# A change to a kernel

A Trainium2 kernel in raw Bass. Each change is traced through the code before it is run; then its result is given, and at the end why.

## The inputs

From the reference program:

~~~python
kernel_name = 'mk_gnn_resnorm_d1_gnn_r32_455fe7'
~~~

The reference program's inputs, by name, type and shape:

~~~text
x: float32 [3125, 128]
src: int32 [53125]
dst: int32 [53125]
L0_gnn_W1: float32 [128, 256]
L0_gnn_as1: float32 [4, 64]
L0_gnn_ad1: float32 [4, 64]
L0_gnn_b1: float32 [256]
L0_gnn_s1W: float32 [128, 256]
L0_gnn_s1b: float32 [256]
L0_gnn_W2: float32 [256, 256]
L0_gnn_as2: float32 [4, 64]
L0_gnn_ad2: float32 [4, 64]
L0_gnn_b2: float32 [256]
L0_gnn_s2W: float32 [256, 256]
L0_gnn_s2b: float32 [256]
L0_gnn_W3: float32 [256, 768]
L0_gnn_as3: float32 [6, 128]
L0_gnn_ad3: float32 [6, 128]
L0_gnn_b3: float32 [128]
L0_gnn_s3W: float32 [256, 128]
L0_gnn_s3b: float32 [128]
~~~

## The kernel

This version passes the check below. Parts that the changes do not touch are left out, as marked.

~~~python
from contextlib import ExitStack
import numpy as np
import concourse.bass as bass
from concourse import mybir
F32 = mybir.dt.float32
I32 = mybir.dt.int32
ALU = mybir.AluOpType
ACT = mybir.ActivationFunctionType
AX = mybir.AxisListType
P = 128
N = 3125
NB = -(-N // P)
NP = NB * P
E = 53125
# ... lines 15 to 17 left out
W = 32
GT = P // W
BN = W - 1
CUTS = 544
CG = 68
# ... lines 23 to 27 left out
NODES = 125
BLKS = N // NODES
TB = 18
ETILES = BLKS * TB
PAIRS_B = TB // 2
PW = 21
EXT = 48
RUN = 2 * EXT + P
CB = 5
CR = CB * TB
NCH = BLKS // CB
GB = TB // 6
# ... lines 40 to 46 stand in the diff
LEADW = ZW - 4 * PW
MEM = 53180
class Dense:
    def __init__(self, number, D, H, C):
        self.number, self.D, self.H, self.C = number, D, H, C
        self.ND = D // P
        self.HC = H * C
# ... lines 54 to 57 left out
DENSE = [Dense(0, 128, 4, 64), Dense(1, 256, 4, 64), Dense(2, 256, 6, 128)]
# ... lines 59 to 85 left out
def general_path(nc, mem, ps, sem, entered, x, src, dst, params, out):
    taken = [0]
    def sb(name, shape, dt=F32):
        size = int(np.prod(shape[1:]))
        a = mem[0:shape[0], taken[0]:taken[0] + size]
        taken[0] += size
        assert taken[0] <= MEM, taken[0]
        if dt is I32:
            a = a.bitcast(I32)
        if len(shape) == 3:
            a = a.rearrange("p (a b) -> p a b", b=shape[2])
        return a
# ... lines 98 to 112 left out
    ident = sb("ident", [P, P])
    iota = sb("iota", [P, W])
    spare = sb("spare", [1, 50], I32)
    ones = sb("ones", [1, P])
# ... lines 117 to 153 left out
    xT = carve([P, 2, 256])
# ... lines 155 to 173 left out
    def onehots_of(l, par):
        at = 2 * GT * l.H * W + par * l.CT * W
# ... lines 176 to 179 left out
    def ab(l, par):
        if l.number == 2 and par == 1:
            return edges[:, 0:1536]
        at = 1792 + par * l.Q * P
# ... lines 184 to 251 left out
    def give_dma(eng, at, *names):
        for k, name in enumerate(names):
            eng.dma_start(spare[0:1, at + 8 * k:at + 8 * k + 8],
                          src[0:8].unsqueeze(0)).then_inc(sem(name), CREDIT[name])
# ... lines 256 to 270 left out
    def pipeline(eng, *stages):
        lags = [lag for lag, _ in stages]
        first, end = -(-max(lags) // 2), (NB + min(lags)) // 2
# ... lines 274 to 291 left out
    ACT_LAG, DVE_LAG = 1, 2
# ... lines 293 to 310 left out
    def cut_sp(sp):
# ... lines 312 to 316 left out
        sp.dma_start(joins_d.unsqueeze(0), cut4[:, 2:4, :]).then_inc(sem("cut_out"), 16)
        sp.wait_ge(sem("cut_out"), 32)
        sp.wait_ge(sem("cut_ready"), 1)
    def cut_pool(pool):
        pool.wait_ge(sem("vectors"), 10)
        pool.iota(boundI, pattern=[[0, 1]], base=BN, channel_multiplier=BN).then_inc(sem("cut_iota"), 1)
        pool.iota(listI, pattern=[[1, TILES]], base=0, channel_multiplier=0).then_inc(sem("cut_iota"), 1)
        pool.iota(numI, pattern=[[CG, NG8]], base=0, channel_multiplier=1).then_inc(sem("cut_iota"), 1)
# ... lines 325 to 333 left out
    def cut_pe(pe):
        pe.wait_ge(sem("cut_first"), 1)
        nc.tensor.matmul(ps[0][:, 0:TILES], lhsT=ones[0:1, :], rhs=firstF, start=True, stop=True).then_inc(sem("cut_spread"), 1)
# ... lines 337 to 339 left out
        for k, (name, rows) in enumerate((("cut_edges", cutD), ("cut_edges", cutS), ("cut_factor", cutF))):
            pe.wait_ge(sem(name), 1)
            for g in range(NG8):
                at = ps[2 + k][:, g * CG:(g + 1) * CG] if g < NG8 - 1 else ps[5 + k][:, 0:CG]
                nc.tensor.transpose(at, rows[:, g, :], ident[0:CG, 0:CG]).then_inc(sem("cut_turned"), 1)
        pe.wait_ge(sem("cut_dst"), 2)
        nc.tensor.matmul(ps[0][:, 0:half], lhsT=ones[0:1, :], rhs=cutE[0:1, 0:half], start=True, stop=True).then_inc(sem("cut_firsts"), 1)
        nc.tensor.matmul(ps[1][:, 0:CG], lhsT=ones[0:1, :], rhs=cutE[0:1, half:CUTS], start=True, stop=True).then_inc(sem("cut_firsts"), 1)
# ... lines 348 to 412 left out
    def general_sync(sp):
# ... lines 414 to 417 left out
        for rows, arr in ((srcR, src), (dstR, dst)):
# ... lines 419 to 422 left out
            sp.dma_start(rows[left // P:left // P + 1, 3, 0:left % P],
                         arr[whole + left // P * P:E].rearrange("(p e) -> p e", p=1)).then_inc(sem("edges_in"), 16)
        sp.wait_ge(sem("nexts_clear"), 1)
        sp.dma_start(nextI[:, 0:3].unsqueeze(2), dst[P:P + 3 * TG * P].rearrange("(g p e) -> p g e", g=3, p=TG)[:, :, 0:1], allow_slow_non_contiguous=True).then_inc(sem("nexts_in"), 16)
        sp.dma_start(nextI[0:TG - 2, 3:4], dst[P * (3 * TG + 1):P * (TILES - 1)].rearrange("(p e) -> p e", e=P)[:, 0:1], allow_slow_non_contiguous=True).then_inc(sem("nexts_in"), 16)
        sp.dma_start(nextI[TG - 2:TG - 1, 3:4], dst[P * (TILES - 1):P * (TILES - 1) + 1].unsqueeze(0), allow_slow_non_contiguous=True).then_inc(sem("nexts_in"), 16)
# ... lines 429 to 443 left out
        sp.dma_start(joins_d[:, 0:TILES].unsqueeze(0), rows4[:, 2:4, :]).then_inc(sem("masks_out"), 16)
        def load_tile_scores(l, c, pair, par):
            first = bases(sp, l, c)
# ... lines 447 to 452 left out
            for t in range(l.CT):
                j = t % GT
                sp.dma_start(bblk[j * W:(j + 1) * W, par, t * l.H:(t + 1) * l.H],
                             dtable[l.number][bass.ds(first[t], W), :]).then_inc(sem(f"bwin{par}"), 16)
# ... lines 457 to 508 left out
                sp.wait_ge(sem("bases_made"), 1)
# ... lines 510 to 537 left out
    def general_gpsimd(pool):
# ... lines 539 to 542 left out
        pool.affine_select(out=ident[:, :], in_=ident[:, :], compare_op=ALU.not_equal, fill=1.0, base=0,
                           pattern=[[-1, P]], channel_multiplier=1).then_inc(sem("ident"), 1)
        pool.iota(iotaI, pattern=[[1, W]], base=0, channel_multiplier=0).then_inc(sem("iota"), 1)
# ... lines 546 to 580 left out
    def general_scalar(act):
# ... lines 582 to 600 left out
        def layers(plan):
            for l in plan:
                s = l.number
                HT = l.HT
                act.wait_ge(sem("bases_made"), 1)
# ... lines 606 to 640 left out
                def chunk(c, pair, par, more):
                    first = bases(act, l, c, ACT_LAG)
# ... lines 643 to 656 left out
                def copy_block(k, pair, par):
                    act.wait_ge(sem("heads_done"), after("heads_done", NB * s + k + 1 - 2))
                    hold(act, "act")
                    nc.scalar.activation(ab(l, par)[:, 0:l.Q * P].rearrange("p (q n) -> p q n", n=P),
                                         sums(l)[:, :, bass.ds(k * P, P)], ACT.Copy).then_inc(sem("sums_copied"), 1)
# ... lines 662 to 674 left out
    def general_tensor(pe):
        entered(pe)
        give(pe, "turned", "turned_used", "summed", "heads_done", "skip_done", "row_scored", "row_turned")
        pe.wait_ge(sem("ident"), 1)
        for k, (name, rows) in enumerate((("dst_float", dstF), ("src_float", srcF), ("factors_made", factR))):
            pe.wait_ge(sem(name), 1)
            for g in range(NG4):
                nc.tensor.transpose(ps[k][:, g * TG:(g + 1) * TG], rows[:, g, :], ident[0:TG, 0:TG]).then_inc(sem("edges_turned"), 1)
        pe.wait_ge(sem("ones"), 1)
        pe.wait_ge(sem("dstE"), 1)
        nc.tensor.matmul(ps[3][:, 0:TILES], lhsT=ones[0:1, :], rhs=dstE[0:1, :], start=True, stop=True).then_inc(sem("firsts"), 1)
        nc.tensor.matmul(ps[6][0:1, 0:TILES], lhsT=ident[:, P - 1:P], rhs=dstE, start=True, stop=True).then_inc(sem("firsts"), 1)
# ... lines 687 to 711 left out
        def layers(plan):
            for l in plan:
                s, H, CT, HT = l.number, l.H, l.CT, l.HT
                rows = g_rows(l)
                def turn(c, par, g):
                    pe.wait_ge(sem("turned_copied"), after("turned_copied", pairs_before(l, c, g)))
                    pe.wait_ge(sem("onehots"), pairs_before(l, c, g) + 1)
                    for k in range(2):
                        nc.tensor.transpose(ps[4][:, k * P:k * P + P], onehots_of(l, par)[:, (g + k) * P:(g + k + 1) * P],
                                            ident[:, :]).then_inc(sem("turned"), 1)
# ... lines 722 to 731 left out
                def score_step(step, c, pair, par):
# ... lines 733 to 739 left out
                    elif step == half + 1:
                        pe.wait_ge(sem("scored"), n + 1)
                        hold(pe, "pe")
                        nc.tensor.transpose(ps[6][0:HT, 0:P], scl[:, 0:HT], ident[:, :]).then_inc(sem("score_turned"), 1)
                    elif step == half + 2:
                        pe.wait_ge(sem("segmax"), n + 1)
                        hold(pe, "pe")
                        nc.tensor.transpose(ps[7][0:1, 0:HT], mseg[0:HT, 0:1], ident[0:HT, 0:HT]).then_inc(sem("ends"), 1)
                        nc.tensor.transpose(ps[7][0:1, 128:128 + HT], mseg[0:HT, P - 1:P], ident[0:HT, 0:HT]).then_inc(sem("ends"), 1)
                    elif step == half + 3:
                        pe.wait_ge(sem("running"), n + 1)
                        nc.tensor.matmul(ps[7][0:HT, 256:257], lhsT=rrow[:, 0:HT], rhs=ones[0:1, 0:1], start=True, stop=True).then_inc(sem("spread"), 1)
                        pe.wait_ge(sem("factor"), n + 1)
                        nc.tensor.matmul(ps[7][:, 384:384 + HT], lhsT=ones[0:1, :], rhs=frow[:, 0:HT], start=True, stop=True).then_inc(sem("spread"), 1)
                    else:
                        pe.wait_ge(sem("wT"), n + 1)
                        hold(pe, "pe")
                        nc.tensor.transpose(ps[6][:, 128:128 + HT], wT[0:HT, :], ident[0:HT, 0:HT]).then_inc(sem("weights_turned"), 1)
# ... lines 758 to 790 left out
                def head_products(k, pair, par):
# ... lines 792 to 794 left out
                    for bank, h0, h1 in halves:
                        for h in range(h0, h1):
                            at = (h - h0) * l.C
# ... lines 798 to 816 left out
    def general_vector(v):
# ... lines 818 to 825 left out
        def score_vectors(layers):
            for l in layers:
                o, a = wofs[l.number], aofs[l.number]
                for k in range(2):
                    for d in range(l.ND):
# ... lines 831 to 833 left out
                        v.tensor_reduce(vvec(l)[:, d, k * l.H:(k + 1) * l.H], prod[:, 0:l.HC].rearrange("p (h c) -> p h c", c=l.C),
                                        axis=AX.X, op=ALU.add).then_inc(sem("vectors"), 1)
# ... lines 836 to 838 left out
        v.memset(ones[:, :], 1.0).then_inc(sem("ones"), 1)
# ... lines 840 to 860 left out
        v.wait_ge(sem("iota"), 1)
# ... lines 862 to 868 left out
        v.tensor_copy(baseI[:, DVE_LAG:DVE_LAG + TILES], dstE[0:1, :]).then_inc(sem("bases_made"), 1)
        v.wait_ge(sem("firsts"), 2)
# ... lines 871 to 891 left out
        def layers(plan):
            for l in plan:
# ... lines 894 to 904 left out
                v.wait_ge(sem("bases_made"), 1)
# ... lines 906 to 910 left out
                def score_step(step, c, pair, par):
# ... lines 912 to 916 left out
                    elif step == half:
# ... lines 918 to 922 left out
                        v.scalar_tensor_tensor(out=scl[:, 0:HT], in0=sc[:, 0:HT], scalar=SLOPE, in1=sc[:, 0:HT],
                                               op0=ALU.mult, op1=ALU.max).then_inc(sem("scored"), 1)
# ... lines 925 to 946 left out
                    elif step == half + 3:
# ... lines 948 to 954 left out
                        v.tensor_tensor(by_head(fdg[0:H, 0:HT]), by_head(fac[0:H, par, 0:HT]),
                                        wide(ident[0:H, 0:H], 2, [H, H, CT]), ALU.mult).then_inc(sem("own_factor"), 1)
                        v.wait_ge(sem("own_factor"), n + 1)
                        v.tensor_reduce(facT[0:H, par, 0:CT], fdg[0:H, 0:HT].rearrange("p (h t) -> p t h", h=H),
                                        axis=AX.X, op=ALU.add).then_inc(sem("head_factor"), 1)
# ... lines 960 to 990 left out
                def chunk(c, pair, par, more):
                    first = bases(v, l, c, DVE_LAG)
# ... lines 993 to 1098 left out
def fast_path(nc, mem, flag, ps, sem, lsem, x, src, dst, params, out):
    at = [0]
    def sb(shape, dt=F32):
        size = int(np.prod(shape[1:]))
        a = mem[0:shape[0], at[0]:at[0] + size]
        at[0] += size
        assert at[0] <= MEM, at[0]
        if dt is I32:
            a = a.bitcast(I32)
        if len(shape) == 3:
            a = a.rearrange("p (a b) -> p a b", b=shape[2])
        return a
# ... lines 1111 to 1117 stand in the diff
    xT = sb([P, 2, N])
    Wt = [sb([P, l.ND, l.HC]) for l in DENSE]
    sWt = [sb([P, l.ND, l.OUT]) for l in DENSE]
    bias = [sb([NODES, 2, l.OUT]) for l in DENSE]
    vv = [sb([P, l.ND, 2 * l.H]) for l in DENSE]
# ... lines 1123 to 1134 stand in the diff
    baseI = sb([1, BLKS * PAIRS_B], I32)
    ident, iotaF, neg21, ones = sb([P, P]), sb([P, P]), sb([P, PW]), sb([P, P])
    m6, ncol = sb([P, 6]), sb([P, 1])
    bd, sc0, scl = sb([GR, GB * 36]), sb([P, 6 * TB]), sb([P, 6 * (TB + 2)])
# ... lines 1139 to 1149 left out
    colI, negI = sb([P, P], I32), sb([P, PW], I32)
    sI, sF = sb([CR, CR], I32), sb([CR, CR])
    rowI, rowF = sb([1, 7 * CR + GR], I32), sb([1, 7 * CR + GR])
    mlow, thr, cnt, cmax, rowix = sb([P, 6]), sb([P, 1]), sb([P, 1]), sb([P, 1]), sb([P, 1], I32)
    inner, startP = sb([P, 1]), sb([P, 1])
    cols, colw = sb([CR, 7]), sb([P, 1])
    offD, offS = sb([CR, NCH], I32), sb([CR, NCH], I32)
    lead = sb([1, LEAD], I32)
    early = [0]
    def scratch(shape, dt=F32):
        a = rbuf[0][0:shape[0], early[0]:early[0] + shape[1]]
# ... lines 1161 to 1167 stand in the diff
    edgeI, edgeF = scratch([BLKS + 1, P], I32), scratch([BLKS + 1, P])
    base, base0, dfirst, lowest, flags = sb([CR, NCH]), sb([CR, NCH]), sb([CR, NCH]), sb([CR, NCH]), sb([P, 2])
# ... lines 1170 to 1176 stand in the diff
    mR = by_chunk(rbuf[1][0:CR, 2240:3365], RUN + 1)
    ne = by_chunk(rbuf[1][0:CR, 3365:4480], RUN - 1)
    sR = by_chunk(wohb[0][0:CR, LEADW:LEADW + 640].bitcast(I32), P)
    sRF, dlR = by_chunk(wohb[0][0:CR, LEADW + 640:LEADW + 1280], P), by_chunk(wohb[0][0:CR, LEADW + 1280:LEADW + 1920], P)
    eqR, fR, dR48 = (by_chunk(wohb[1][0:CR, LEADW + k * 640:LEADW + (k + 1) * 640], P) for k in range(3))
    stage = [stage0, sumb[1][:, 0:512].rearrange("p (k c) -> p k c", k=2),
# ... lines 1183 to 1190 stand in the diff
        return DVE_STEPS.index(name) + 1
    def rows_of(l, B):
        return rbuf[B % 3][:, 0:TB * l.ROW].rearrange("p (t c) -> p t c", c=l.ROW)
    def sums_of(l, B):
# ... lines 1195 to 1197 left out
    def wide_weights(l, B, t):
        end = LEADW + (t + 1) * l.H * PW
        return wohb[B % 2][:, end - ZW:end]
# ... lines 1201 to 1219 left out
            else:
                eng.wait_ge(lsem("evacuated"), q + 1)
    def prepare_sp(sp):
        sp.dma_start(headI[:, 0:415].unsqueeze(2), dst[0:415 * P].rearrange("(a p e) -> a p e", a=1, e=P)[:, :, 0:1],
# ... lines 1224 to 1248 stand in the diff
        for l in DENSE[1:]:
            sp.wait_ge(sem(f"score_weights{l.number}"), 48)
        sp.wait_ge(sem("feats0_out"), 80)
        sp.wait_ge(sem("prep_rows_out"), 32)
    def fast_sp(sp):
        def load_mask(B):
# ... lines 1255 to 1259 left out
            sp.dma_start(mask[B % 2][0:l.HT, :], wide(mask_d[i * TB:(i + 1) * TB, :], 1, [TB, l.H, RUN + 1])).then_inc(lsem(f"mask{B % 2}"), 16)
        def load_locals(B):
# ... lines 1262 to 1266 left out
            for g in range(GB):
                sp.dma_start(dlb[B % 2][:, g, :], wide(dloc_d[i * TB + 6 * g:i * TB + 6 * g + 6, :], 1, [6, PW, P])).then_inc(lsem(f"locals{B % 2}"), 16)
        def store_row(B):
            l, i = placed(B)
            if l.number < 2:
                nxt = DENSE[l.number + 1]
                sp.wait_ge(lsem("row_scores"), 2 * (B + 1))
                sp.dma_start(feats[l.number + 1][i * NODES:(i + 1) * NODES, :], rowb[B % 2][:, 0:nxt.ROW]).then_inc(lsem(f"row_stored{B % 2}"), 16)
# ... lines 1275 to 1283 left out
        sp.wait_ge(sem("prep_rows_out"), 32)
# ... lines 1285 to 1288 left out
        for l in DENSE:
# ... lines 1290 to 1293 left out
            for k, name in enumerate(("b", "sb")):
                sp.dma_start(bias[l.number][:, k, :], w[name].unsqueeze(0).broadcast_to([NODES, l.OUT])).then_inc(lsem("late_weights"), 16)
        load_locals(2)
        for B in range(TOTAL):
# ... lines 1298 to 1311 left out
    def gather_block(pool, B):
        l, i = placed(B)
        rows = rows_of(l, B)
        for t in range(TB):
            if i >= 3 and t % 2 == 0:
                pool.wait_ge(lsem("summed"), PAIRS_B * (B - 3) + t // 2 + 1)
            pool.indirect_dma_start(out=rows[:, t, :], out_offset=None, in_=feats[l.number],
                                    in_offset=bass.IndirectOffsetOnAxis(ap=idx[:, i * TB + t:i * TB + t + 1], axis=0)
                                    ).then_inc(sem(f"rows{B % 3}"), 16)
# ... lines 1321 to 1327 stand in the diff
        const(rowI[:, CR:6 * CR], [[625, NCH], [NODES, CB], [0, TB]])
        const(rowI[:, 6 * CR:7 * CR], [[0, CB], [1, TB]])
        const(rowI[:, 7 * CR:7 * CR + GR], [[0, 6], [1, PW]])
        const(qI, [[-CB, NCH], [-1, CB], [0, TB]], channel_multiplier=1)
        const(dI, [[-1, BLKS]], channel_multiplier=1)
        const(sI, [[-2, CR // 2], [0, 2]], channel_multiplier=1)
        const(mI, [[-PW, 6]], channel_multiplier=1)
        const(pI, [[0, 1]], channel_multiplier=1)
        const(colI, [[1, P]])
# ... lines 1337 to 1343 stand in the diff
        for c in range(NCH):
            pool.indirect_dma_start(out=sR[:, c, :], out_offset=None, in_=src_p.unsqueeze(1),
                                    in_offset=bass.IndirectOffsetOnAxis(ap=offS[:, c:c + 1], axis=0)).then_inc(sem("src_rows"), 16)
        for c in range(NCH):
            pool.indirect_dma_start(out=dR[:, c, :], out_offset=None, in_=dst_p.unsqueeze(1),
                                    in_offset=bass.IndirectOffsetOnAxis(ap=offD[:, c:c + 1], axis=0)).then_inc(sem("dst_rows"), 16)
        pool.wait_ge(sem("dve_made"), dve_count("indices_made"))
        pool.wait_ge(sem("feats0_out"), 16 * NCH)
# ... lines 1352 to 1354 left out
    def fast_pool(pool):
        pool.wait_ge(sem("prep_rows_out"), 32)
        pool.wait_ge(sem("dve_made"), dve_count("tables_made"))
        for B in range(1, TOTAL):
            l, i = placed(B)
            if l.number and i == 0:
                for par, count in enumerate(stored(B - 1)):
                    pool.wait_ge(lsem(f"row_stored{par}"), count)
# ... lines 1363 to 1379 stand in the diff
        def exponential(B):
            l, i = placed(B)
            act.wait_ge(lsem("exponents"), B + 1)
            nc.scalar.activation(wT[0:l.HT, :], expo[0:l.HT, :], ACT.Exp).then_inc(lsem("weights_T"), 1)
        def evacuate(B, p, bases):
# ... lines 1385 to 1394 left out
            nc.scalar.activation(o.rearrange("p (d h) w -> p d h w", h=l.H), i_, ACT.Copy).then_inc(lsem("evacuated"), 1)
# ... lines 1396 to 1399 left out
        def keep_turned(B):
            l, i = placed(B)
            if l.number < 2:
                act.wait_ge(lsem("row_turned"), B + 1)
                nc.scalar.activation(xT[:, :, i * NODES:(i + 1) * NODES], ps[6][:, 0:2 * NODES].rearrange("p (d n) -> p d n", n=NODES),
                                     ACT.Copy).then_inc(lsem("turned_kept"), 1)
        def keep_scores(B):
            l, i = placed(B)
            if l.number < 2:
                H = DENSE[l.number + 1].H
                act.wait_ge(lsem("row_scored"), B + 1)
                nc.scalar.activation(rowb[B % 2][:, 256:256 + H], ps[6][0:NODES, 256:256 + H], ACT.Copy).then_inc(lsem("row_scores"), 1)
                nc.scalar.activation(dnode[(l.number + 1) % 2][:, i, 0:H], ps[6][0:NODES, 256 + H:256 + 2 * H], ACT.Copy).then_inc(lsem("row_scores"), 1)
# ... lines 1413 to 1417 left out
        act.wait_ge(sem("dve_made"), dve_count("tables_made"))
        for B in range(TOTAL):
# ... lines 1420 to 1437 left out
                    deviation(B - 1)
            if not more:
                elu(B)
                keep_turned(B)
# ... lines 1442 to 1474 stand in the diff
        last.then_inc(sem("pe_prep"), 1)
        pe.wait_ge(sem("dve_made"), dve_count("firsts"))
        nc.tensor.matmul(ps[1][0:CR, 16:16 + NCH], lhsT=sF, rhs=dfirst, start=True, stop=True).then_inc(sem("pe_prep"), 1)
        pe.wait_ge(sem("dve_made"), dve_count("bases_made"))
        for c in range(NCH):
            last = nc.tensor.matmul(ps[4][0:1, c * CR:(c + 1) * CR], lhsT=base[:, c:c + 1], rhs=ident[0:CR, 0:CR], start=True, stop=True)
        last.then_inc(sem("pe_prep"), 1)
        pe.wait_ge(sem("dve_made"), dve_count("local_rows"))
        for c in range(NCH):
            last = nc.tensor.transpose(ps[3][:, c * CR:(c + 1) * CR], dlR[:, c, :], ident[0:CR, 0:CR])
        last.then_inc(sem("pe_prep"), 1)
        pe.wait_ge(sem("dve_made"), dve_count("base_row_kept"))
        nc.tensor.matmul(ps[5][:, 0:ETILES], lhsT=ones[0:1, :], rhs=baseF, start=True, stop=True).then_inc(sem("pe_prep"), 1)
        pe.wait_ge(sem("dve_made"), dve_count("flags_made"))
        nc.tensor.matmul(ps[6][0:1, 0:2], lhsT=ones[:, 0:1], rhs=flags, start=True, stop=True).then_inc(sem("pe_prep"), 1)
        pe.wait_ge(sem("dve_made"), dve_count("factor_rows"))
# ... lines 1491 to 1500 stand in the diff
                last = nc.tensor.matmul(ps[3][0:GR, g * l.H:(g + 1) * l.H], lhsT=gt[B % 2].rearrange("p t w -> p (t w)")[:, g * GR:(g + 1) * GR],
                                        rhs=dnode[l.number % 2][:, i, 0:l.H], start=True, stop=True)
            last.then_inc(lsem("d_windows"), 1)
# ... lines 1504 to 1511 left out
        def turn_scores(B):
            l, i = placed(B)
            s, H, HT = scores_of(l), l.H, l.HT
            pe.wait_ge(lsem("scored"), B + 1)
# ... lines 1516 to 1519 left out
        def turn_weights(B):
            l, i = placed(B)
            pe.wait_ge(lsem("weights_T"), B + 1)
            nc.tensor.transpose(ps[4][:, 128:128 + l.HT], wT[0:l.HT, :], ident[0:l.HT, 0:l.HT]).then_inc(lsem("weights_back"), 1)
# ... lines 1524 to 1588 left out
        pe.wait_ge(sem("dve_made"), dve_count("tables_made"))
        for B in range(TOTAL):
# ... lines 1591 to 1650 left out
    def prepare_dve(v):
        v.memset(padS, 0).then_inc(sem("pads_made"), 1)
        v.memset(lead, -1).then_inc(sem("pads_made"), 1)
# ... lines 1654 to 1661 left out
        v.tensor_copy(rowF, rowI).then_inc(sem("dve_made"), 1)
# ... lines 1663 to 1665 left out
        v.tensor_copy(headF, headI).then_inc(sem("dve_made"), 1)
        v.wait_ge(sem("pe_prep"), pe_count("heads_spread"))
# ... lines 1668 to 1670 left out
        v.tensor_copy(rowix[0:BLKS + 1, :], cmax[0:BLKS + 1, :]).then_inc(sem("dve_made"), 1)
        v.wait_ge(sem("pe_prep"), pe_count("columns"))
# ... lines 1673 to 1686 left out
        link(v, v.tensor_copy(edgeF, edgeI))
        link(v, v.tensor_scalar(below[:, 0:P], edgeF, thr[0:BLKS + 1, :], None, ALU.is_lt))
        link(v, v.tensor_reduce(inner[0:BLKS + 1, :], below[:, 0:P], axis=AX.X, op=ALU.add))
        v.scalar_tensor_tensor(out=startP[0:BLKS + 1, :], in0=cmax[0:BLKS + 1, :], scalar=float(P), in1=inner[0:BLKS + 1, :],
                               op0=ALU.mult, op1=ALU.add).then_inc(sem("dve_made"), 1)
        v.wait_ge(sem("pe_prep"), pe_count("offsets_spread"))
        v.tensor_scalar(offS, ps[1][0:CR, 0:NCH], cols[:, 0:1], float(EXT), ALU.add, ALU.add)
# ... lines 1694 to 1703 stand in the diff
        v.tensor_copy(idx, ps[2][:, 0:ETILES]).then_inc(sem("dve_made"), 1)
        v.wait_ge(sem("dst_rows"), 16 * NCH)
        link(v, v.tensor_copy(dRF, dR))
        own = dRF[:, :, EXT:EXT + P]
        v.tensor_copy(dfirst, dRF[:, :, EXT:EXT + 1].rearrange("p c o -> p (c o)")).then_inc(sem("dve_made"), 1)
        link(v, v.tensor_tensor(dR48, own, dRF[:, :, 2 * EXT:2 * EXT + P], ALU.is_equal))
        v.wait_ge(sem("pe_prep"), pe_count("pair_firsts"))
        link(v, v.tensor_tensor(base0, ps[1][0:CR, 16:16 + NCH], cols[:, 1:1 + NCH], ALU.subtract))
        link(v, v.tensor_scalar(base0, base0, 0.0, float(NODES), ALU.max, ALU.min))
        v.tensor_scalar(base, base0, late[:, 0:1], None, ALU.mult).then_inc(sem("dve_made"), 1)
        v.wait_ge(sem("dve_made"), dve_count("bases_made"))
        link(v, v.tensor_tensor(lowest, base, cols[:, 1:1 + NCH], ALU.add))
        v.tensor_tensor(dlR, own, wide(lowest, 2, [CR, NCH, P]), ALU.subtract).then_inc(sem("dve_made"), 1)
        v.tensor_reduce(flags[0:CR, 0:1], dR48, axis=AX.XY, op=ALU.max).then_inc(sem("dve_made"), 1)
        v.wait_ge(sem("pe_prep"), pe_count("base_row"))
        v.tensor_copy(baseF, ps[4][0:1, 0:ETILES]).then_inc(sem("dve_made"), 1)
        pair_bases = ps[4][0:1, 0:ETILES].rearrange("p (b t) -> p b t", t=2)[:, :, 0]
        v.tensor_copy(baseI, pair_bases)
        v.wait_ge(sem("dve_made"), dve_count("base_row_kept"))
# ... lines 1723 to 1728 left out
        v.wait_ge(sem("pe_prep"), pe_count("flags_summed"))
        link(v, v.tensor_reduce(total[:, 0:1], ps[6][0:1, 0:2], axis=AX.X, op=ALU.add))
        link(v, v.tensor_tensor(total[:, 1:2], total[:, 0:1], gaps[:, 1:2], ALU.add))
        v.tensor_scalar(flag, total[:, 1:2], 0.0, None, ALU.is_gt).then_inc(sem("dve_made"), 1)
        link(v, v.tensor_tensor(ne, dRF[:, :, 0:RUN - 1], dRF[:, :, 1:RUN], ALU.not_equal))
        v.tensor_scalar(mR[:, :, 1:RUN], ne, -BIG, None, ALU.mult).then_inc(sem("dve_made"), 1)
        link(v, v.tensor_tensor(eqR, sRF, own, ALU.is_equal))
        v.tensor_tensor(fR, eqR, ne[:, :, EXT:EXT + P], ALU.mult).then_inc(sem("dve_made"), 1)
        v.wait_ge(sem("pe_prep"), pe_count("locals_turned"))
        link(v, v.tensor_copy(dloc, ps[3][:, 0:ETILES]))
        v.wait_ge(sem("baseB_made"), 1)
        link(v, v.tensor_tensor(bmul.rearrange("p (b t) -> p b t", t=6), baseB[0:GR, :].rearrange("p (b t) -> p b t", t=6),
                                wide(m6[0:GR, :], 1, [GR, BLKS * GB, 6]), ALU.mult))
        link(v, v.tensor_reduce(basew, bmul.rearrange("p (b t) -> p b t", t=6), axis=AX.X, op=ALU.add))
        link(v, v.tensor_scalar(basew, basew, colw[0:GR, :], None, ALU.add))
        v.wait_ge(sem("pe_prep"), pe_count("factors_turned"))
        v.tensor_scalar(fact, ps[0][:, 0:ETILES], 1.0, None, ALU.add).then_inc(sem("dve_made"), 1)
        v.wait_ge(sem("dve_made"), dve_count("tables_made"))
    def fast_dve(v):
        def spread_blocks(B):
            l, i = placed(B)
            v.wait_ge(lsem("d_windows"), B + 1)
            v.tensor_tensor(bd[:, 0:GB * 6 * l.H].rearrange("p (g t h) -> p g t h", t=6, h=l.H),
                            ps[3][0:GR, 0:GB * l.H].rearrange("p (g h) -> p g h", h=l.H).unsqueeze(2).broadcast_to([GR, GB, 6, l.H]),
                            m6[0:GR, :].unsqueeze(1).unsqueeze(3).broadcast_to([GR, GB, 6, l.H]), ALU.mult).then_inc(lsem("d_blocks"), 1)
        def score(B):
# ... lines 1755 to 1760 left out
            v.scalar_tensor_tensor(out=scores_of(l)[:, l.H:l.H + l.HT], in0=sc0[:, 0:l.HT], scalar=SLOPE, in1=sc0[:, 0:l.HT],
                                   op0=ALU.mult, op1=ALU.max).then_inc(lsem("scored"), 1)
# ... lines 1763 to 1779 left out
        def weight_windows(B, g):
# ... lines 1781 to 1786 left out
            v.tensor_tensor(woh_of(l, B)[:, 6 * g:6 * g + 6, :, :], oh[B % 2][:, 6 * g:6 * g + 6, :].unsqueeze(2).broadcast_to([P, 6, l.H, PW]),
                            w.unsqueeze(3).broadcast_to([P, 6, l.H, PW]), ALU.mult).then_inc(lsem("weighted"), 1)
        def window_totals(B):
# ... lines 1790 to 1792 left out
            v.tensor_tensor(m, ps[3][0:GR, 256:256 + GB * 6 * l.H].rearrange("p (g t h) -> p g t h", t=6, h=l.H),
                            m6[0:GR, :].unsqueeze(1).unsqueeze(3).broadcast_to([GR, GB, 6, l.H]), ALU.mult).then_inc(lsem("own_weights"), 1)
# ... lines 1795 to 1854 left out
        def normalize(B):
            l, i = placed(B)
            if l.number < 2 or i < 0:
                return
            r = rstd[i % 2]
            v.wait_ge(lsem("deviations"), i + 1)
            dep("norm_scale", v.reciprocal(r[:, 2:3], r[:, 1:2]))
# ... lines 1862 to 1867 stand in the diff
        for B in range(TOTAL):
            l, i = placed(B)
            more, prior = i < BLKS - 1, i > 0
            if i == 0:
# ... lines 1872 to 1924 left out
def build(nc, x, src, dst, params, out):
    ctx = ExitStack()
    with ctx:
        sems = {}
        def sem(name):
            if name not in sems:
                sems[name] = ctx.enter_context(nc.semaphore(name))
            return sems[name]
# ... lines 1933 to 1939 left out
        mem = ctx.enter_context(nc.sbuf_tensor("mem", [P, MEM], F32))
        flag = ctx.enter_context(nc.sbuf_tensor("flag", [1, 1], I32))
        ps = [ctx.enter_context(nc.psum_tensor(f"ps{i}", [P, 512], F32)) for i in range(8)]
        known, fast = fast_path(nc, mem, flag[0:1, 0:1], ps, sem, branch(), x, src, dst, params, out)
# ... lines 1944 to 1951 left out
            eng.wait_ge(sem("dve_made"), known)
# ... lines 1953 to 1993 left out
~~~

## The check

Each version is built for the chip and then run in the instruction-level simulator with its race detector on. The run must end, and the outputs must be finite and agree with the reference within bounds. A version can fail by a data race, a semaphore race, a deadlock, NaN or inf, wrong values, a read of memory that it has not written, or a refusal by the build. The simulator fills memory that was never written with NaN and refuses most reads of bytes that still belong to an earlier tile.

## Change 1, to the kernel above

~~~diff
--- before.py
+++ after.py
@@ -40,7 +40,8 @@
 GR = 6 * PW
 LEAD = P
 PADDED = 435 * P
-TRAIL = PADDED - LEAD - E
+TRAIL = 19 * P
+PADALL = LEAD + E + TRAIL
 SUMW = 148
 ZB = (0, 1, 2, 7)
 ZW = 128
@@ -1111,7 +1112,7 @@
     def dram(name, shape, dt=F32):
         return nc.dram_tensor(name, shape, dt, kind="Internal").ap()
     feats = [dram(f"feats{l.number}", (N, l.ROW)) for l in DENSE]
-    dst_p, src_p = dram("dst_p", (PADDED,), I32), dram("src_p", (PADDED,), I32)
+    dst_p, src_p = dram("dst_p", (PADALL,), I32), dram("src_p", (PADALL,), I32)
     mask_d = dram("mask_d", (ETILES, RUN + 1))
     dloc_d = dram("dloc_d", (ETILES, P))
     rbuf = [sb([P, TB * 262]) for _ in range(3)]
@@ -1123,12 +1124,14 @@
     dnode = [sb([NODES, BLKS, 6]) for _ in range(2)]
     sumb = [sb([P, 12 * SUMW]) for _ in range(2)]
     wohb = [sb([P, LEADW + TB * 6 * PW]) for _ in range(2)]
+    windows0 = at[0]
     oh = [sb([P, TB, PW]) for _ in range(2)]
     oht = [sb([GR, GB, P]) for _ in range(2)]
     gt = [sb([NODES, TB, PW]) for _ in range(2)]
     gm = [sb([GR, GB, NODES]) for _ in range(2)]
     dlb = [sb([GR, GB, P]) for _ in range(2)]
     mask = [sb([6 * TB, RUN + 1]) for _ in range(2)]
+    assert at[0] - windows0 >= BLKS * P
     idx = sb([P, ETILES], I32)
     fact, dloc, baseB = sb([P, ETILES]), sb([P, ETILES]), sb([P, ETILES])
     basew = sb([GR, BLKS * GB])
@@ -1161,7 +1164,7 @@
         early[0] += shape[1]
         assert early[0] <= TB * 262, early[0]
         return a.bitcast(I32) if dt is I32 else a
-    padD, padS = xT[0:1, 1, 0:TRAIL].bitcast(I32), xT[32:33, 1, 0:TRAIL].bitcast(I32)
+    padD, padS = sb([P, TRAIL // P], I32), sb([P, TRAIL // P], I32)
     dI, dF0, dF = sb([BLKS + 1, BLKS], I32), sb([BLKS + 1, BLKS]), sb([BLKS + 1, BLKS])
     qI, qF = scratch([BLKS, NCH * CR], I32), scratch([BLKS, NCH * CR])
     headI, headF, below = scratch([1, 416], I32), scratch([1, 416]), scratch([BLKS + 1, 416])
@@ -1170,7 +1173,8 @@
     late = sb([CR, 1])
     baseF, gap, gaps, total, anyflag = sb([1, ETILES]), sb([1, BLKS * PAIRS_B]), sb([1, 2]), sb([1, 2]), sb([1, 1])
     stage0 = sb([P, 2, 256])
-    X = rbuf[2][0:NODES, 0:BLKS * 132].rearrange("p (b c) -> p b c", c=132)
+    X = rbuf[2][0:NODES, 0:BLKS * 132].rearrange("p (k c) -> p k c", c=132)
+    XI = mem[0:NODES, windows0:windows0 + BLKS * P].rearrange("p (k c) -> p k c", c=P)
     by_chunk = lambda a, w: a.rearrange("p (c e) -> p c e", e=w)
     dR = by_chunk(rbuf[1][0:CR, 0:NCH * RUN].bitcast(I32), RUN)
     dRF = by_chunk(rbuf[1][0:CR, 1120:2240], RUN)
@@ -1183,8 +1187,10 @@
              sumb[0][:, 0:1536].rearrange("p (k c) -> p k c", k=2)]
     prod = sumb[1][:, 512:1280]
     bmul = sumb[1][0:GR, 1280:1730]
-    PE_STEPS = ("columns", "heads_spread", "x_turned0", "x_turned1", "x_turned2", "x_turned3", "offsets_spread", "x_turned4", "x_turned5", "x_turned6", "x_scores", "src_turned", "pair_firsts", "base_row", "locals_turned", "bases_spread", "flags_summed", "factors_turned")
-    DVE_STEPS = ("rows_cast", "heads_cast", "tile_found", "starts_found", "offsets_made", "x_vectors", "x_scored", "src_cast", "indices_made", "firsts", "bases_made", "local_rows", "flags_made", "base_row_kept", "path_known", "mask_rows", "factor_rows", "tables_made")
+    PE_STEPS = ("heads_spread", "columns", "x_turned0", "x_turned1", "offsets_spread", "x_turned2", "x_turned3", "x_turned4", "x_turned5", "x_turned6",
+                "x_scores0", "x_scores1", "x_scores2", "x_scores3", "x_scores4", "src_turned", "pair_firsts", "base_row", "locals_turned", "bases_spread", "flags_summed", "factors_turned", "node_scores")
+    DVE_STEPS = ("rows_cast", "heads_cast", "tile_found", "starts_found", "offsets_made", "x_vectors",
+                 "x_scored0", "x_scored1", "x_scored2", "x_scored3", "x_scored4", "src_cast", "indices_made", "firsts", "bases_made", "local_rows", "flags_made", "base_row_kept", "path_known", "mask_rows", "factor_rows", "tables_made")
     def pe_count(name):
         return PE_STEPS.index(name) + 1
     def dve_count(name):
@@ -1224,25 +1230,26 @@
                      allow_slow_non_contiguous=True).then_inc(sem("heads_in"), 16)
         sp.dma_start(headI[:, 415:416], dst[415 * P:415 * P + 1].unsqueeze(0), allow_slow_non_contiguous=True).then_inc(sem("heads_in"), 16)
         sp.dma_start(dst_p[LEAD:LEAD + E].rearrange("(p e) -> p e", e=425), dst.rearrange("(p e) -> p e", e=425)).then_inc(sem("dst_padded"), 16)
+        sp.wait_ge(sem("pads_made"), 3)
+        sp.dma_start(dst_p[LEAD + E:PADALL].rearrange("(p e) -> p e", p=P), padD).then_inc(sem("dst_padded"), 16)
+        sp.dma_start(dst_p[0:LEAD].unsqueeze(0), lead).then_inc(sem("dst_padded"), 16)
         sp.dma_start(src_p[LEAD:LEAD + E].rearrange("(p e) -> p e", e=425), src.rearrange("(p e) -> p e", e=425)).then_inc(sem("src_padded"), 16)
-        sp.wait_ge(sem("pads_made"), 3)
-        sp.dma_start(dst_p[LEAD + E:PADDED].unsqueeze(0), padD).then_inc(sem("dst_padded"), 16)
-        sp.dma_start(dst_p[0:LEAD].unsqueeze(0), lead).then_inc(sem("dst_padded"), 16)
-        sp.dma_start(src_p[LEAD + E:PADDED].unsqueeze(0), padS).then_inc(sem("src_padded"), 16)
+        sp.dma_start(src_p[LEAD + E:PADALL].rearrange("(p e) -> p e", p=P), padS).then_inc(sem("src_padded"), 16)
+        for c in range(NCH):
+            sp.wait_ge(sem("X_copied"), c + 1)
+            sp.wait_ge(sem("dve_made"), dve_count(f"x_scored{c}"))
+            sp.dma_start(feats[0].rearrange("(p k) c -> p k c", k=BLKS)[:, c * CB:(c + 1) * CB, :],
+                         X[:, c * CB:(c + 1) * CB, :]).then_inc(sem("feats0_out"), 16)
+        sp.wait_ge(sem("dve_made"), dve_count("local_rows"))
+        sp.dma_start(dloc_d.rearrange("(c r) e -> r c e", r=CR), dlR).then_inc(sem("prep_rows_out"), 16)
+        sp.wait_ge(sem("dve_made"), dve_count("mask_rows"))
+        sp.dma_start(mask_d.rearrange("(c r) e -> r c e", r=CR), mR).then_inc(sem("prep_rows_out"), 16)
         for l in DENSE[1:]:
             w = params[l.number]
             sp.dma_start(Wt[l.number], w["W"].rearrange("(d p) c -> p d c", p=P)).then_inc(sem(f"score_weights{l.number}"), 16)
             for k, name in enumerate(("as", "ad")):
                 sp.dma_start(stage[l.number][:, k, :], w[name].rearrange("h c -> (h c)").unsqueeze(0).broadcast_to([P, l.HC])
                              ).then_inc(sem(f"score_weights{l.number}"), 16)
-        sp.wait_ge(sem("dve_made"), dve_count("x_scored"))
-        for c in range(NCH):
-            sp.dma_start(feats[0][c * 625:(c + 1) * 625, :].rearrange("(b p) c -> p b c", p=NODES),
-                         X[:, c * CB:(c + 1) * CB, :]).then_inc(sem("feats0_out"), 16)
-        sp.wait_ge(sem("dve_made"), dve_count("local_rows"))
-        sp.dma_start(dloc_d.rearrange("(c r) e -> r c e", r=CR), dlR).then_inc(sem("prep_rows_out"), 16)
-        sp.wait_ge(sem("dve_made"), dve_count("mask_rows"))
-        sp.dma_start(mask_d.rearrange("(c r) e -> r c e", r=CR), mR).then_inc(sem("prep_rows_out"), 16)
     def settled_sp(sp):
         sp.wait_ge(sem("src_padded"), 32)
         sp.wait_ge(sem("dst_padded"), 48)
@@ -1321,7 +1328,7 @@
     def prepare_pool(pool):
         def const(ap, pattern, base=0, channel_multiplier=0):
             pool.iota(ap, pattern=pattern, base=base, channel_multiplier=channel_multiplier).then_inc(sem("iotas"), 1)
-        pool.iota(padD, pattern=[[1, TRAIL]], base=4000, channel_multiplier=0).then_inc(sem("pads_made"), 1)
+        pool.iota(padD, pattern=[[1, TRAIL // P]], base=4000, channel_multiplier=TRAIL // P).then_inc(sem("pads_made"), 1)
         const(thrI, [[0, 1]], channel_multiplier=NODES)
         const(idI, [[1, P]], channel_multiplier=-1)
         const(rowI[:, 0:CR], [[0, CB], [P, TB]], base=-EXT)
@@ -1337,7 +1344,7 @@
         const(negI, [[-1, PW]])
         pool.wait_ge(sem("dve_made"), dve_count("tile_found"))
         pool.wait_ge(sem("dst_padded"), 48)
-        pool.indirect_dma_start(out=edgeI, out_offset=None, in_=dst_p.rearrange("(t e) -> t e", e=P),
+        pool.indirect_dma_start(out=edgeI, out_offset=None, in_=dst_p[0:PADDED].rearrange("(t e) -> t e", e=P),
                                 in_offset=bass.IndirectOffsetOnAxis(ap=rowix[0:BLKS + 1, 0:1], axis=0)).then_inc(sem("edge_tile"), 16)
         pool.wait_ge(sem("dve_made"), dve_count("offsets_made"))
         pool.wait_ge(sem("src_padded"), 32)
@@ -1363,17 +1370,19 @@
             gather_block(pool, B)
     def prepare_act(act):
         w = params[0]
+        for c in range(NCH):
+            act.dma_start(XI[:, c * CB:(c + 1) * CB, :], x.rearrange("(p k) c -> p k c", k=BLKS)[:, c * CB:(c + 1) * CB, :]).then_inc(sem("x_in"), 16)
         act.dma_start(Wt[0], w["W"].rearrange("(d p) c -> p d c", p=P)).then_inc(sem("score_weights0"), 16)
         for k, name in enumerate(("as", "ad")):
             act.dma_start(stage[0][:, k, :], w[name].rearrange("h c -> (h c)").unsqueeze(0).broadcast_to([P, 256])
                           ).then_inc(sem("score_weights0"), 16)
-        for c in range(NCH):
-            act.dma_start(X[:, c * CB:(c + 1) * CB, 0:P],
-                          x[c * 625:(c + 1) * 625, :].rearrange("(b p) c -> p b c", p=NODES)).then_inc(sem("x_in"), 16)
         for k in range(7):
             n = min(4, BLKS - 4 * k)
             act.wait_ge(sem("pe_prep"), pe_count(f"x_turned{k}"))
-            nc.scalar.activation(xT[:, 0, 4 * k * NODES:(4 * k + n) * NODES], ps[5 + k % 2][:, 0:n * NODES], ACT.Copy).then_inc(sem("xT_made"), 1)
+            nc.scalar.activation(xT[:, 0, :].rearrange("f (p k) -> f k p", k=BLKS)[:, 4 * k:4 * k + n, :],
+                                 ps[5 + k % 2][:, 0:n * NODES].rearrange("f (k p) -> f k p", p=NODES), ACT.Copy).then_inc(sem("xT_made"), 1)
+        for c in range(NCH):
+            nc.scalar.activation(X[:, c * CB:(c + 1) * CB, 0:P], XI[:, c * CB:(c + 1) * CB, :], ACT.Copy).then_inc(sem("X_copied"), 1)
         act.wait_ge(sem("pe_prep"), pe_count("bases_spread"))
         nc.scalar.activation(baseB, ps[5][:, 0:ETILES], ACT.Copy).then_inc(sem("baseB_made"), 1)
     def fast_act(act):
@@ -1442,33 +1451,34 @@
                 keep_scores(B)
                 deviation(B)
     def prepare_pe(pe):
-        pe.wait_ge(sem("dve_made"), dve_count("rows_cast"))
+        pe.wait_ge(sem("dve_made"), dve_count("heads_cast"))
+        nc.tensor.matmul(ps[0][0:BLKS + 1, 0:416], lhsT=ones[0:1, 0:BLKS + 1], rhs=headF, start=True, stop=True).then_inc(sem("pe_prep"), 1)
         for k in range(7):
             nc.tensor.matmul(ps[4][0:CR, k:k + 1], lhsT=rowF[0:1, k * CR:(k + 1) * CR], rhs=ones[0:1, 0:1], start=True, stop=True)
         nc.tensor.matmul(ps[4][0:GR, 8:9], lhsT=rowF[0:1, 7 * CR:7 * CR + GR], rhs=ones[0:1, 0:1], start=True, stop=True).then_inc(sem("pe_prep"), 1)
-        pe.wait_ge(sem("dve_made"), dve_count("heads_cast"))
-        nc.tensor.matmul(ps[0][0:BLKS + 1, 0:416], lhsT=ones[0:1, 0:BLKS + 1], rhs=headF, start=True, stop=True).then_inc(sem("pe_prep"), 1)
         def turn_x(k):
             n = min(4, BLKS - 4 * k)
             pe.wait_ge(sem("x_in"), 16 * NCH)
             if k >= 2:
                 pe.wait_ge(sem("xT_made"), k - 1)
             for j in range(n):
-                last = nc.tensor.transpose(ps[5 + k % 2][:, j * NODES:(j + 1) * NODES], X[:, 4 * k + j, 0:P], ident[0:NODES, 0:NODES])
+                last = nc.tensor.transpose(ps[5 + k % 2][:, j * NODES:(j + 1) * NODES], XI[:, 4 * k + j, :], ident[0:NODES, 0:NODES])
             last.then_inc(sem("pe_prep"), 1)
-        for k in range(4):
+        for k in range(2):
             turn_x(k)
         pe.wait_ge(sem("dve_made"), dve_count("starts_found"))
         for c in range(NCH):
             nc.tensor.matmul(ps[1][0:CR, c:c + 1], lhsT=qF[:, c * CR:(c + 1) * CR], rhs=startP[0:BLKS, :], start=True, stop=True)
         nc.tensor.matmul(ps[1][0:BLKS, 8:9], lhsT=dF, rhs=startP[0:BLKS + 1, :], start=True, stop=True).then_inc(sem("pe_prep"), 1)
-        for k in range(4, 7):
+        for k in range(2, 7):
             turn_x(k)
         pe.wait_ge(sem("dve_made"), dve_count("x_vectors"))
         pe.wait_ge(sem("xT_made"), 7)
-        for b in range(BLKS):
-            last = nc.tensor.matmul(ps[7][0:NODES, 8 * b:8 * b + 8], lhsT=xT[:, 0, b * NODES:(b + 1) * NODES], rhs=vv[0][:, 0, :], start=True, stop=True)
-        last.then_inc(sem("pe_prep"), 1)
+        columns = xT[:, 0, :].rearrange("f (p k) -> f k p", k=BLKS)
+        for k in range(BLKS):
+            last = nc.tensor.matmul(ps[7][0:NODES, 4 * k:4 * k + 4], lhsT=columns[:, k, :], rhs=vv[0][:, 0, 0:4], start=True, stop=True)
+            if k % CB == CB - 1:
+                last.then_inc(sem("pe_prep"), 1)
         pe.wait_ge(sem("dve_made"), dve_count("src_cast"))
         for c in range(NCH):
             last = nc.tensor.transpose(ps[2][:, c * CR:(c + 1) * CR], sRF[:, c, :], ident[0:CR, 0:CR])
@@ -1491,10 +1501,15 @@
         for c in range(NCH):
             last = nc.tensor.transpose(ps[0][:, c * CR:(c + 1) * CR], fR[:, c, :], ident[0:CR, 0:CR])
         last.then_inc(sem("pe_prep"), 1)
+        for b in range(BLKS):
+            last = nc.tensor.matmul(ps[7][0:NODES, 128 + 4 * b:132 + 4 * b], lhsT=xT[:, 0, b * NODES:(b + 1) * NODES], rhs=vv[0][:, 0, 4:8], start=True, stop=True)
+        last.then_inc(sem("pe_prep"), 1)
     def fast_pe(pe):
         def spread_windows(B):
             l, i = placed(B)
             pe.wait_ge(lsem("node_windows"), B + 1)
+            if B == 0:
+                pe.wait_ge(lsem("node_scores_kept"), 1)
             if l.number and i == 0:
                 pe.wait_ge(lsem("row_scores"), 2 * BLKS * l.number)
             for g in range(GB):
@@ -1694,10 +1709,10 @@
         v.tensor_scalar(offD, ps[1][0:CR, 0:NCH], cols[:, 0:1], None, ALU.add).then_inc(sem("dve_made"), 1)
         v.tensor_scalar(flags[0:BLKS, 1:2], ps[1][0:BLKS, 8:9], float(TB * P), None, ALU.is_gt)
         score_vectors(v, DENSE[0]).then_inc(sem("dve_made"), 1)
-        v.wait_ge(sem("pe_prep"), pe_count("x_scores"))
-        scored = ps[7][0:NODES, 0:200].rearrange("p (b c) -> p b c", c=8)
-        v.tensor_copy(X[:, :, P:P + 4], scored[:, :, 0:4])
-        v.tensor_copy(dnode[0][:, :, 0:4], scored[:, :, 4:8]).then_inc(sem("dve_made"), 1)
+        scored = ps[7][0:NODES, 0:4 * BLKS].rearrange("p (k c) -> p k c", c=4)
+        for c in range(NCH):
+            v.wait_ge(sem("pe_prep"), pe_count(f"x_scores{c}"))
+            v.tensor_copy(X[:, c * CB:(c + 1) * CB, P:P + 4], scored[:, c * CB:(c + 1) * CB, :]).then_inc(sem("dve_made"), 1)
         v.wait_ge(sem("src_rows"), 16 * NCH)
         v.tensor_copy(sRF, sR).then_inc(sem("dve_made"), 1)
         v.wait_ge(sem("pe_prep"), pe_count("src_turned"))
@@ -1862,6 +1877,8 @@
             if i >= 2:
                 v.wait_ge(lsem(f"out{i % 2}"), 16 * (i // 2))
             v.tensor_scalar(yb[i % 2], ysum[i % 2], moment[i % 2][:, 0:1], r[:, 2:3], ALU.subtract, ALU.mult).then_inc(lsem("normalized"), 1)
+        v.wait_ge(sem("pe_prep"), pe_count("node_scores"))
+        v.tensor_copy(dnode[0][:, :, 0:4], ps[7][0:NODES, 128:128 + 4 * BLKS].rearrange("p (b c) -> p b c", c=4)).then_inc(lsem("node_scores_kept"), 1)
         for B in range(2):
             for part in range(4):
                 build_windows(v, B, part)
~~~

### Trace

1. The hunks in order.
- `TRAIL` becomes 19·128 = 2432. `PADALL` = 128 + 53125 + 2432 = 55685, five more than `PADDED` = 55680.
- `dst_p` and `src_p` grow to `PADALL`.
- `windows0` marks the start of `oh`, with an assert on the region size.
- `padD` and `padS` leave `xT` and become `[128, 19]` tiles.
- `X` is re-labelled (node = p·25 + k). The new `XI` aliases `oh`…`dlb[0]`.
- `PE_STEPS` and `DVE_STEPS` are reordered, `x_scores` and `x_scored` split in five, and `node_scores` is added.
- `prepare_sp`: pad stores reshaped, `feats[0]` stored per chunk after `X_copied`, later weights moved to the end.
- The `padD` iota becomes two-dimensional, and the `edgeI` gather reads `dst_p[0:PADDED]`.
- `prepare_act`: `x` loads into `XI`, `xT` is written with stride 25, and five copies `XI`→`X` increment `X_copied`.
- `prepare_pe`: order of `ps[0]`/`ps[4]` matmuls swapped, turns split 2 + 5, scores written to `ps[7]` in five groups, node scores to `ps[7][:, 128:228]`.
- `fast_pe` waits on `node_scores_kept`.
- `prepare_dve` copies `ps[7]` per chunk, and `fast_dve` copies node scores into `dnode[0]`.

2. Space and shapes. SBUF grows by 38 words. The total cannot be formed, since lines 1139 to 1149 are left out. The window region holds 756 (`oh`) + 768 (`oht`) + 756 (`gt`) + 750 (`gm`) + 768 (`dlb`) + 450 (`mask`) = 4248 words, and `XI` needs 3200, so the assert holds. `dst_p[LEAD + E:PADALL]` has 2432 = 128·19 elements, matching `padD`. `PADDED` = 435·128 divides by `P` for the gather view. `dst_padded` still receives 3·16 = 48 and `src_padded` 32. The iota gives 4000 + 19p + j, the same ascending run as before.

3. Step counts. PE increments in code order: heads_spread 1, columns 2, x_turned0/1 3–4, offsets_spread 5, x_turned2..6 6–10, x_scores0..4 11–15, src_turned 16, on to factors_turned 22 and node_scores 23. This matches the tuple. DVE: x_vectors 6, x_scored0..4 7–11, src_cast 12, tables_made 22, also matching. The `columns` matmuls read `rowF`; the wait for `heads_cast` (2) is above `rows_cast` (1), and `rowF` is copied first, so that read is covered.

4. Can the new order deadlock? PE `turn_x(0)` needs only `x_in` = 80, issued at the top of `prepare_act`. `turn_x(2)` needs `xT_made` ≥ 1, which ACT gives after `pe_prep` ≥ 3. `starts_found` on DVE needs heads_spread and columns, both earlier on PE. SP waits on `X_copied`, which follows the seventh `xT` copy. The weights for layers 1 and 2 now come after `mask_rows`; no printed line of `prepare_dve` waits on them before that point. No cycle appears in the printed lines.

5. Layout. `XI[p, k]` is row p·25 + k of `x`. The transpose of `XI[:, k, :]` gives `[f, p]`, and the view `"f (p k) -> f k p"` puts it at column p·25 + k, so `xT[:, 0, :]` is in node order as before. `columns[:, k, :]` is a stationary operand with column step 25, 125 columns; the result lands at partition p, columns 4k..4k+3, and goes to `X[p, k, 128:132]`. The store through `"(p k) c -> p k c"` returns it to row p·25 + k. The node scores use `xT[:, 0, b*125:(b+1)*125]`, the block layout that `dnode` had. Values are consistent.

6. `XI` against its aliases. ACT reads `XI` with no `x_in` wait of its own, but it has waited on `pe_prep` for x_turned6, and PE waited on `x_in` ≥ 80. The first writers of `oh`…`mask` are in the fast phase. `fast_sp` waits on `prep_rows_out` ≥ 32, and those stores are issued after SP passed `X_copied` ≥ 5. `fast_dve` follows `baseB_made`, raised by the ACT instruction after the five copies. Both chains lead through the last read of `XI`.

7. `ps[7]` in the score loop. PE runs 25 matmuls into `ps[7][0:NODES, 4 * k:4 * k + 4]` and increments at `k % CB == CB - 1`. DVE runs `v.wait_ge(sem("pe_prep"), pe_count(f"x_scores{c}"))` and then reads `scored[:, c * CB:(c + 1) * CB, :]`.
- c = 0: matmul k = 4 raises `pe_prep` to 11. DVE reads columns 0..19 of `ps[7]`, partitions 0..124. PE goes on to k = 5, writing columns 20..23 of `ps[7]`, partitions 0..124.
- c = 2: `pe_prep` = 13 after k = 14. DVE reads columns 40..59 while k = 15..24 write columns 60..99.
- c = 4: `pe_prep` = 15 after k = 24. DVE reads columns 80..99, and all 25 writes are complete.

Does any wait hold PE between the groups? The loop body contains only the matmul and the increment. The next PE wait is `pe.wait_ge(sem("dve_made"), dve_count("src_cast"))`, after k = 24. So for c = 0..3 the DVE read is unordered with every later matmul. `ps[7]` is `[P, 512]` fp32, 2 KiB per partition, one bank, and both engines cover all four quadrants. The Trainium skill, page "PSUM — Partial Sum Buffer", states that a TensorE write and a VectorE read on the same bank and quadrant collide even at disjoint columns, and that guarding must go by bank and quadrant, not by address. The old code read `ps[7]` once, after the single increment on the last matmul; that ordering is what the change removed. The missing order is in the semaphore structure and holds on every schedule. This is a PSUM bank conflict.

8. The later use of `ps[7]`. The node-score matmuls follow PE's wait on `factor_rows` (21), above x_scored4 (11), so they are ordered after the five DVE reads. `fast_dve` reads columns 128..227 after `pe_prep` ≥ 23. `spread_windows(0)` waits on `node_scores_kept` before reading `dnode[0]`. Bank 7 is also in `ZB`; the fast-phase lines that use it are left out.

9. `X` and the stores. ACT writes `X[:, chunk, 0:128]` and DVE writes `X[:, chunk, 128:132]`, disjoint SBUF bytes. SP waits on both `X_copied` ≥ c + 1 and x_scored{c} before each store. `feats0_out` reaches 80, the value that `prepare_pool` and `settled_sp` wait for. `ps[5]` and `ps[6]` keep their alternation under `xT_made` ≥ k − 1, which closes the reuse of those banks.

10. Weighing. Counts, layouts, pads and aliasing close on printed lines. A build refusal is possible from the 38 extra words or the strided stationary operand, but no printed line shows it. The one fault that follows from printed lines is step 7: DVE reads bank 7 for chunks 0 to 3 while PE still writes other columns of it, with no wait between them. The bytes are disjoint, so a pass remains possible if the detector went by address only, but the rule is by bank and quadrant. The forecast is a data race, as a bank conflict on `ps[7]` at the first chunk copy.

Verdict before the run: it fails with a data race (chance of passing: 17 in 100).

### Result

The version failed with a data race.

~~~text
PsumBankConflict: PSUM bank conflict (core 0): DVE READ(ps7) and the earlier PE WRITE(ps7) both use PSUM bank 7, partitions 0-31, and nothing orders them: the earlier instruction is PE instruction #55 and engine DVE is only synchronized with PE instructions through #45.
Prior Instruction I-25892 :  PE Matmult out=[dt.float32@ps7_set+56:[[512, 125], [1, 4]]] in=[dt.float32@mem_set+25006:[[53180, 128], [1, 4]], dt.float32@mem_set+14162:[[53180, 128], [25, 125]]] start_tensor_calc=True stop_tensor_calc=True tile_size=(128, 128) tile_position=(0, 0)  update:S[pe_prep]++1
Current Instruction I-35330 : DVE TensorCopy wait:S[pe_prep]>=11 out=[dt.float32@mem_set+9560:[[53180, 125], [132, 5], [1, 4]]] in=[dt.float32@ps7_set:[[512, 125], [1, 20]]]  update:S[dve_made]++1
~~~

## Trying a fix

Step 7 found this fault at c = 0. `pe_prep` >= 11 orders only through PE #45, matmul k = 4; `ps7_set+56` makes #55 k = 14. Each later group needs a wait for the preceding `x_scored` copy, which preserves the per-chunk copies and stores.

~~~diff
--- before.py
+++ after.py
@@ -1477,4 +1477,6 @@
         columns = xT[:, 0, :].rearrange("f (p k) -> f k p", k=BLKS)
         for k in range(BLKS):
+            if k and k % CB == 0:
+                pe.wait_ge(sem("dve_made"), dve_count(f"x_scored{k // CB - 1}"))
             last = nc.tensor.matmul(ps[7][0:NODES, 4 * k:4 * k + 4], lhsT=columns[:, k, :], rhs=vv[0][:, 0, 0:4], start=True, stop=True)
             if k % CB == CB - 1:
~~~

PE waits for `dve_made` 7, 8, 9 and 10 before groups 1 to 4, so every copy from `ps[7]` precedes the next write. Each awaited copy needs only an earlier PE group, so no cycle forms, and no count or space changes. The printed uses of other banks look ordered. The remaining risk is a hidden fault in the `XI` aliasing or the fast phase, whose lines are partly left out. Chance of passing: 83 in 100.

The patched version passed the check.

The run confirms that the four waits remove the conflict and that no second fault appears in the simulator; the patched version was not run on a chip. The patch cures the fault. It gives up the overlap of a chunk's copy with the next group's matmuls, but keeps the per-chunk copies and stores. "Each later group needs a wait" is too strong: separate free banks would also do. No other printed place needs mending.

## Why change 1 failed

The deciding rule is in the Trainium skill, "PSUM — Partial Sum Buffer": two engines on one bank and quadrant collide even at disjoint columns. The original kernel read `ps[7]` only after the last matmul's increment.

A chip would be harmed whenever the accesses overlap in time (not run): by that page, status 1004 and wrong read data, a smaller share of it for a small footprint such as this 20-column read than for a whole bank.

The trace in hindsight. Step 7 decided it, with the right cause; its example of a partner was k = 5, and it covered the later matmul that the message names. One phrase there is false: "The old code read `ps[7]` once"; it made two `tensor_copy` reads, both after one wait. Step 1 is wrong that `DVE_STEPS` is reordered: its order stays, and only `x_scored` is split in five. The counts of steps 1 to 3 recompute (4248, 3200, 55685; 23 and 22 steps). Step 6's claim about the first writers of `oh`…`mask` and step 4's deadlock check rested partly on left-out lines; the patched version passed with both unchanged. The first result settles step 10's doubts: the build accepted the 38 words and the stride-25 operand, and the detector goes by bank.

To carry over. When one wait on a finished matmul loop is split into per-chunk waits, check whether TensorE still writes the same PSUM bank and quadrant while an earlier chunk is read. Disjoint columns do not separate the two engines.
